# A change to a kernel

A Trainium2 kernel in raw Bass. Each change is traced through the code before it is run; then its result is given, and at the end why.

## The inputs

The reference program's inputs, by name, type and shape:

~~~text
r_dense_features: float32 [2048, 128]
ids: int32 [2048, 26]
tbl_0: float32 [12500, 128]
tbl_1: float32 [12500, 128]
tbl_2: float32 [1250, 128]
tbl_3: float32 [125000, 128]
tbl_4: float32 [1000, 128]
tbl_5: float32 [1000, 128]
tbl_6: float32 [1000, 128]
tbl_7: float32 [1250, 128]
tbl_8: float32 [1000, 128]
tbl_9: float32 [1000, 128]
tbl_10: float32 [1000, 128]
tbl_11: float32 [1000, 128]
tbl_12: float32 [1250, 128]
tbl_13: float32 [12500, 128]
tbl_14: float32 [1000, 128]
tbl_15: float32 [1250, 128]
tbl_16: float32 [1000, 128]
tbl_17: float32 [1250, 128]
tbl_18: float32 [1000, 128]
tbl_19: float32 [1000, 128]
tbl_20: float32 [12500, 128]
tbl_21: float32 [1000, 128]
tbl_22: float32 [12500, 128]
tbl_23: float32 [1250, 128]
tbl_24: float32 [12500, 128]
tbl_25: float32 [1250, 128]
W_top1: float32 [479, 512]
b_top1: float32 [512]
W_top2: float32 [512, 256]
b_top2: float32 [256]
W_top3: float32 [256, 1]
~~~

## The kernel

This version passes the check below.

~~~python
from contextlib import ExitStack
import concourse.bass as bass
from concourse import mybir
F32 = mybir.dt.float32
F32R = mybir.dt.float32r
U32 = mybir.dt.uint32
I32 = mybir.dt.int32
ACT = mybir.ActivationFunctionType
ALU = mybir.AluOpType
P = 128
NT = 26
NF = NT + 1
OH = 8
NX = NF - OH
SLOT = 32
S = P // SLOT
Q = P // S
TPP = 2
CW = TPP * P
STEPS = 8
GQ = TPP * Q // STEPS
TG = 4
NTG = -(-NX // TG)
NK = (NF - 1) // 2
WRAP = NF + NK
NOWRAP = NF - NK
KT = 3
FPK = NF // KT
KP = FPK * NK
assert OH == STEPS
SCHEDULE = []
for _k in range(STEPS):
    _tl, _at = divmod(_k, STEPS // TPP)
    SCHEDULE.append(("pick", _k))
    if _at == STEPS // TPP - 1:
        SCHEDULE += [("turn", _tl, 1), ("turn", _tl, 2)]
    SCHEDULE.append(("dots", _k))
    if _at == STEPS // TPP - 2:
        SCHEDULE += [("turn", _tl, 0)]
    if _at == STEPS // TPP - 1:
        SCHEDULE += [("turn", _tl, j) for j in range(3, NTG)]
    if _k == STEPS // 2 - 1:
        SCHEDULE.append(("mlp",))
INFLOW = [w for w in SCHEDULE if w[0] in ("pick", "turn")]
TP = len(INFLOW)
LAST_TURN = [INFLOW.index(("turn", tl, NTG - 1)) for tl in range(TPP)]
assert TP % 2 == 0
def wait_above_zero(eng, sem, count):
    if not isinstance(count, int) or count > 0:
        eng.wait_ge(sem, count)
def dlrm_tower(nc, dense, dense_cols, ids, ids_rows, gathered, picked, w1_pairs, w1_dense, b1, w2, b2, w3, z_dram,
               out):
    B, D = dense.shape
    TILES = B // P
    NP = TILES // TPP
    N1 = w1_dense.shape[1]
    N2 = w2.shape[1]
    M1 = N1 // P
    M2 = N2 // P
    MLP = M1 + M2 + 1
    V = picked[0].shape[0]
    VC = 8
    VP = V // VC
    HALF = VC // 2
    RAW = 3
    assert D == P and V == VP * VC and VP <= P and NF * NK == NF * (NF - 1) // 2
    with ExitStack() as ctx:
        def sb(name, shape, dt=F32):
            return ctx.enter_context(nc.sbuf_tensor(name, shape, dt))
        def psum(name, shape):
            return ctx.enter_context(nc.psum_tensor(name, shape, F32))
        def sem(name):
            return ctx.enter_context(nc.semaphore(name))
        ident = sb("ident", [P, P])
        idx = sb("idx", [P, TPP, NT], U32)
        x = sb("x", [P, TPP, NX, D])
        table_hl = sb("table_hl", [P, OH, VC, 2, D], F32R)
        row_id = sb("row_id", [P, VC])
        ids_b = sb("ids_b", [P, OH, CW], I32)
        onehot = sb("onehot", [P, VC, CW], F32R)
        xt = sb("xt", [P, 2, CW, SLOT])
        zs = sb("zs", [P, 2, NF, TPP, Q])
        zt = sb("zt", [P, KT + 1, CW])
        w1_sb = sb("w1_sb", [P, KT + 1, N1])
        w2_sb = sb("w2_sb", [P, M1, N2])
        w3_sb = sb("w3_sb", [P, M2])
        b1_sb = sb("b1_sb", [P, M1])
        b2_sb = sb("b2_sb", [P, M2])
        h1 = sb("h1", [P, M1, CW])
        h2 = sb("h2", [P, M2, CW])
        y_sb = sb("y_sb", [1, 2, CW])
        raw = zs[:].rearrange("p o g t q -> p (o g t q)")[0:VP, 0:RAW * VC * D].rearrange("p (r n) -> p r n", r=RAW)
        ps_t = psum("ps_t", [P, 2, TG * P])
        ps_g = psum("ps_g", [P, 2, GQ, P])
        ps_m = psum("ps_m", [P, 2, 2 * CW])
        ident_zeroed = sem("ident_zeroed")
        ident_ready = sem("ident_ready")
        pad_zeroed = sem("pad_zeroed")
        row_id_ready = sem("row_id_ready")
        raw_loaded = [sem(f"raw_loaded{i}") for i in range(RAW)]
        high_ready = sem("high_ready")
        low_ready = sem("low_ready")
        weights_loaded = sem("weights_loaded")
        ids_b_loaded = [sem(f"ids_b_loaded{i}") for i in range(2)]
        idx_loaded = [sem(f"idx_loaded{i}") for i in range(TPP)]
        dense_loaded = [sem(f"dense_loaded{i}") for i in range(TPP)]
        x_loaded = [sem(f"x_loaded{i}") for i in range(TPP)]
        onehot_made = sem("onehot_made")
        onehot_used = sem("onehot_used")
        tp_ready = sem("tp_ready")
        tp_moved = sem("tp_moved")
        dots_ready = sem("dots_ready")
        dots_moved = sem("dots_moved")
        z_stored = sem("z_stored")
        zt_loaded = sem("zt_loaded")
        mlp_ready = sem("mlp_ready")
        mlp_moved = sem("mlp_moved")
        y_stored = sem("y_stored")
        y_free = sem("y_free")
        Z_DMAS = 3 * S
        GATHERS = NX - 1
        block = ctx.enter_context(nc.Block())
        @block.sync
        def _(sp):
            def turn_pairs(u):
                src = zs[:, bass.ds(u % 2, 1)].rearrange("p o g t q -> p (o g) (t q)")
                for s in range(S):
                    at = SLOT * s
                    dst = z_dram[0:NF * WRAP, s].rearrange("(f g) q -> f g q", f=NF)
                    sp.dma_start(dst[0:NOWRAP, 1:NF], src[at:at + NOWRAP, 1:NF]).then_inc(z_stored, 16)
                    sp.dma_start(dst[NOWRAP:NF, NOWRAP + 1:NF], src[at + NOWRAP:at + NF, NOWRAP + 1:NF])\
                        .then_inc(z_stored, 16)
                    sp.dma_start(dst[NOWRAP:NF, NF:WRAP], src[at + NOWRAP:at + NF, 0:NK]).then_inc(z_stored, 16)
            def load_pairs(u):
                for k in range(KT):
                    row = FPK * k * (WRAP + 1) + 1
                    rows = z_dram[row:row + FPK * (WRAP + 1)].rearrange("(f g) s q -> f g (s q)", f=FPK)
                    sp.dma_start(zt[0:KP, k, :], rows[:, 0:NK]).then_inc(zt_loaded, 16)
                sp.dma_start(zt[:, KT, :], dense_cols[bass.ds(u, 1)].rearrange("o d n -> (o d) n"))\
                    .then_inc(zt_loaded, 16)
            def store_y(u):
                sp.wait_ge(mlp_moved, (u + 1) * MLP)
                sp.nop(nofuse=True)
                sp.dma_start(out[bass.ds(u * CW, CW)].rearrange("(o b) -> o b", o=1),
                             y_sb[:, bass.ds(u % 2, 1)].rearrange("p o n -> p (o n)")).then_inc(y_stored, 16)
                sp.wait_ge(y_stored, (u + 1) * 16)
                sp.nop(nofuse=True)
                sp.sem_inc(y_free, 1)
            def pair(u, first=False):
                sp.wait_ge(dots_moved, (u + 1) * STEPS)
                sp.nop(nofuse=True)
                turn_pairs(u)
                sp.wait_ge(z_stored, (u + 1) * (16 * Z_DMAS))
                sp.nop(nofuse=True)
                if not first:
                    sp.wait_ge(mlp_moved, (u - 1) * MLP + M1)
                    sp.nop(nofuse=True)
                load_pairs(u)
                sp.wait_ge(zt_loaded, (u + 1) * (16 * (KT + 1)))
                sp.nop(nofuse=True)
                if not first:
                    store_y(u - 1)
            sp.sem_inc(y_free, 2)
            for k in range(OH):
                if k >= RAW:
                    sp.wait_ge(low_ready, k - RAW + 1)
                sp.dma_start(raw[:, k % RAW], picked[k].rearrange("(p c) d -> p (c d)", c=VC))\
                    .then_inc(raw_loaded[k % RAW], 16)
            sp.dma_start(w1_sb[0:KP, 0:KT], w1_pairs.rearrange("(k p) n -> p k n", k=KT)).then_inc(weights_loaded, 16)
            sp.dma_start(w1_sb[:, KT], w1_dense).then_inc(weights_loaded, 16)
            sp.dma_start(w2_sb[:], w2.rearrange("(k p) n -> p k n", p=P)).then_inc(weights_loaded, 16)
            with nc.allow_non_contiguous_dma(reason="a few hundred words, once"):
                sp.dma_start(w3_sb[:], w3.rearrange("(k p) o -> p (k o)", p=P)).then_inc(weights_loaded, 16)
                sp.dma_start(b1_sb[:], b1.rearrange("(k p) -> p k", p=P)).then_inc(weights_loaded, 16)
                sp.dma_start(b2_sb[:], b2.rearrange("(k p) -> p k", p=P)).then_inc(weights_loaded, 16)
            pair(0, first=True)
            with sp.Fori(1, NP) as u:
                pair(u)
            store_y(NP - 1)
        @block.gpsimd
        def _(pool):
            def gather(tl):
                for f in range(GATHERS):
                    pool.indirect_dma_start(
                        x[:, tl, 1 + f, :], None, gathered[f][1],
                        bass.IndirectOffsetOnAxis(ap=idx[:, tl, gathered[f][0]:gathered[f][0] + 1], axis=0))\
                        .then_inc(x_loaded[tl], 16)
            nc.gpsimd.iota(row_id[:], pattern=[[1, VC]], base=0, channel_multiplier=VC,
                           allow_small_or_imprecise_dtypes=True).then_inc(row_id_ready, 1)
            nc.gpsimd.memset(ident[:], 0.0).then_inc(ident_zeroed, 1)
            nc.gpsimd.memset(xt[:, :, :, NF:SLOT], 0.0).then_inc(pad_zeroed, 1)
            pool.wait_ge(ident_zeroed, 1)
            nc.gpsimd.affine_select(out=ident[:], in_=ident[:], compare_op=ALU.not_equal, fill=1.0, base=0,
                                    pattern=[[-1, P]], channel_multiplier=1).then_inc(ident_ready, 1)
            for tl in range(TPP):
                pool.wait_ge(idx_loaded[tl], 16)
                gather(tl)
            with pool.Fori(1, NP) as u:
                for tl in range(TPP):
                    pool.wait_ge(idx_loaded[tl], (u + 1) * 16)
                    pool.nop(nofuse=True)
                    pool.wait_ge(tp_ready, (u - 1) * TP + (LAST_TURN[tl] + 1))
                    pool.nop(nofuse=True)
                    gather(tl)
        @block.tensor
        def _(pe):
            def pick(v, k, at):
                wait_above_zero(pe, tp_moved, v * TP + (at - 1))
                if isinstance(v, int) and v == 0:
                    pe.wait_ge(low_ready, k + 1)
                for c in range(VC):
                    if c % HALF == 0:
                        pe.wait_ge(onehot_made, v * (2 * OH) + (2 * k + c // HALF + 1))
                    for part in (1, 0):
                        mm = nc.tensor.matmul(ps_t[:, at % 2, 0:CW], table_hl[0:VP, k, c, part, :], onehot[0:VP, c, :],
                                              start=(c == 0 and part == 1), stop=(c == VC - 1 and part == 0))
                    if c == HALF - 1:
                        mm.then_inc(onehot_used, 1)
                mm.then_inc(tp_ready, 1)
            def turn(v, tl, j, at):
                if j == 0:
                    pe.wait_ge(dense_loaded[tl], (v + 1) * 16)
                    pe.wait_ge(x_loaded[tl], (v + 1) * (16 * GATHERS))
                wait_above_zero(pe, tp_moved, v * TP + (at - 1))
                fs = range(TG * j, min(TG * (j + 1), NX))
                for f in fs:
                    mm = nc.tensor.transpose(ps_t[:, at % 2, (f - fs[0]) * P:(f - fs[0] + 1) * P], x[:, tl, f, :],
                                             ident[:])
                mm.then_inc(tp_ready, 1)
            def dots(u, k, parity):
                if k == 0:
                    pe.wait_ge(tp_moved, (u + 1) * TP)
                wait_above_zero(pe, dots_moved, u * STEPS + (k - 1))
                for q in range(GQ):
                    a = (k * GQ + q) * S
                    mm = nc.tensor.matmul(ps_g[:, k % 2, q, 0:S * NF].rearrange("p (s f) -> p s f", s=S),
                                          xt[:, parity, a:a + S, :].rearrange("p s f -> p (s f)"),
                                          xt[:, parity, a:a + S, 0:NF], start=True, stop=True)
                mm.then_inc(dots_ready, 1)
            def mlp(u):
                pe.wait_ge(zt_loaded, (u + 1) * (16 * (KT + 1)))
                for m in range(M1):
                    wait_above_zero(pe, mlp_moved, u * MLP + max(m - 1, 0))
                    for k in range(KT + 1):
                        n = KP if k < KT else D
                        mm = nc.tensor.matmul(ps_m[:, m % 2, 0:CW], w1_sb[0:n, k, m * P:(m + 1) * P], zt[0:n, k, :],
                                              start=(k == 0), stop=(k == KT))
                    mm.then_inc(mlp_ready, 1)
                pe.wait_ge(mlp_moved, u * MLP + M1)
                for m in range(M2):
                    for k in range(M1):
                        mm = nc.tensor.matmul(ps_m[:, m % 2, 0:CW], w2_sb[:, k, m * P:(m + 1) * P], h1[:, k, :],
                                              start=(k == 0), stop=(k == M1 - 1))
                    mm.then_inc(mlp_ready, 1)
                pe.wait_ge(mlp_moved, u * MLP + (M1 + M2))
                for k in range(M2):
                    mm = nc.tensor.matmul(ps_m[0:1, 0, 0:CW], w3_sb[:, k:k + 1], h2[:, k, :],
                                          start=(k == 0), stop=(k == M2 - 1))
                mm.then_inc(mlp_ready, 1)
            def pair(u, parity, inflow=True, products=True, perceptron=True):
                at = 0
                for work in SCHEDULE:
                    if work[0] == "pick" and inflow:
                        pick(u + 1, work[1], at)
                        at += 1
                    elif work[0] == "turn" and inflow:
                        turn(u + 1, work[1], work[2], at)
                        at += 1
                    elif work[0] == "dots" and products:
                        dots(u, work[1], parity)
                    elif work[0] == "mlp" and perceptron:
                        mlp(u - 1)
            pe.wait_ge(ident_ready, 1)
            pe.wait_ge(pad_zeroed, 1)
            pair(-1, 1, products=False, perceptron=False)
            pe.wait_ge(weights_loaded, 16 * 6)
            pair(0, 0, perceptron=False)
            pair(1, 1)
            with pe.Fori(1, NP // 2 - 1) as i:
                pair(2 * i, 0)
                pair(2 * i + 1, 1)
            pair(NP - 2, 0)
            pair(NP - 1, 1, inflow=False, perceptron=False)
            mlp(NP - 2)
            mlp(NP - 1)
        @block.scalar
        def _(act):
            def load_tile(v, tl):
                t = v * TPP + tl
                act.dma_start(idx[:, tl, :],
                              ids.bitcast(U32).rearrange("(p t) f -> p t f", p=P)[:, bass.ds(t, 1)]
                              .rearrange("p o f -> p (o f)")).then_inc(idx_loaded[tl], 16)
                act.dma_start(x[:, tl, 0, :],
                              dense.rearrange("(p t) d -> p t d", p=P)[:, bass.ds(t, 1)]
                              .rearrange("p o d -> p (o d)")).then_inc(dense_loaded[tl], 16)
            def load_ids_b(v, h):
                ks = slice(h * OH // 2, (h + 1) * OH // 2)
                act.dma_start(ids_b[:, ks, :].rearrange("p k n -> p (k n)"),
                              ids_rows[bass.ds(v, 1), ks].rearrange("o k n -> o (k n)")
                              .to_broadcast([P, OH // 2 * CW])).then_inc(ids_b_loaded[h], 16)
            def move_features(v, work, at, parity, more):
                act.wait_ge(tp_ready, v * TP + (at + 1))
                if work[0] == "pick":
                    nc.scalar.copy(xt[:, parity, :, NX + work[1]], ps_t[:, at % 2, 0:CW]).then_inc(tp_moved, 1)
                    return
                tl, j = work[1:]
                n = min(TG, NX - TG * j)
                nc.scalar.copy(xt[:, parity, tl * P:(tl + 1) * P, TG * j:TG * j + n],
                               ps_t[:, at % 2, 0:n * P].rearrange("p (f b) -> p b f", f=n)).then_inc(tp_moved, 1)
                if j == NTG - 1 and more:
                    load_tile(v + 1, tl)
            def move_mlp(u, u_parity):
                for m in range(M1):
                    act.wait_ge(mlp_ready, u * MLP + (m + 1))
                    nc.scalar.activation(h1[:, m, :], ps_m[:, m % 2, 0:CW], ACT.Relu,
                                         bias=b1_sb[:, m:m + 1]).then_inc(mlp_moved, 1)
                for m in range(M2):
                    act.wait_ge(mlp_ready, u * MLP + (M1 + m + 1))
                    nc.scalar.activation(h2[:, m, :], ps_m[:, m % 2, 0:CW], ACT.Relu,
                                         bias=b2_sb[:, m:m + 1]).then_inc(mlp_moved, 1)
                act.wait_ge(mlp_ready, (u + 1) * MLP)
                act.wait_ge(y_free, u + 1)
                nc.scalar.copy(y_sb[:, u_parity, :], ps_m[0:1, 0, 0:CW]).then_inc(mlp_moved, 1)
            def pair(u, parity, perceptron=True, more=True):
                at = 0
                for work in SCHEDULE:
                    if work[0] in ("pick", "turn"):
                        if at == 0 and not (isinstance(u, int) and u < 1):
                            act.wait_ge(dots_moved, u * STEPS)
                        move_features(u + 1, work, at, parity, more)
                        at += 1
                    elif work[0] == "mlp" and perceptron:
                        move_mlp(u - 1, parity)
                    if work in (("pick", OH // 2 - 1), ("pick", OH - 1)) and more:
                        load_ids_b(u + 2, work[1] // (OH // 2))
            for tl in range(TPP):
                load_tile(0, tl)
            for h in range(2):
                load_ids_b(0, h)
            for k in range(OH):
                act.wait_ge(raw_loaded[k % RAW], 16 * (k // RAW + 1))
                nc.scalar.copy(table_hl[0:VP, k, :, 0, :], raw[:, k % RAW].rearrange("p (c d) -> p c d", c=VC))\
                    .then_inc(high_ready, 1)
            pair(-1, 0, perceptron=False)
            act.wait_ge(weights_loaded, 16 * 6)
            pair(0, 1, perceptron=False)
            pair(1, 0)
            with act.Fori(1, NP // 2 - 1) as i:
                pair(2 * i, 1)
                pair(2 * i + 1, 0)
            pair(NP - 2, 1, more=False)
            move_mlp(NP - 2, 0)
            move_mlp(NP - 1, 1)
        @block.vector
        def _(dve):
            def make_onehot(v, k):
                for c in range(VC):
                    if c == 0:
                        wait_above_zero(dve, onehot_used, v * OH + k)
                    elif c == HALF:
                        last_pick = INFLOW.index(("pick", (k - 1) % OH)) + 1
                        wait_above_zero(dve, tp_ready, v * TP + (last_pick if k > 0 else last_pick - TP))
                    last = nc.vector.tensor_scalar(onehot[0:VP, c, :], ids_b[0:VP, k, :],
                                                   row_id[0:VP, c:c + 1], None, ALU.is_equal)
                    if c % HALF == HALF - 1:
                        last.then_inc(onehot_made, 1)
            def move_dots(u, k, parity):
                dve.wait_ge(dots_ready, u * STEPS + (k + 1))
                if k == 0:
                    wait_above_zero(dve, z_stored, (u - 1) * (16 * Z_DMAS))
                tl, g = divmod(k, STEPS // TPP)
                for s in range(S):
                    rows = slice(SLOT * s, SLOT * s + NF)
                    last = nc.vector.tensor_copy(zs[rows, parity, :, tl, g * GQ:(g + 1) * GQ],
                                                 ps_g[rows, k % 2, :, s * NF:(s + 1) * NF]
                                                 .rearrange("p q g -> p g q"))
                last.then_inc(dots_moved, 1)
            def pair(u, parity, inflow=True, products=True):
                for k in range(STEPS + 1):
                    if k % (OH // 2) == 0 and k < STEPS and inflow:
                        dve.wait_ge(ids_b_loaded[k // (OH // 2)], (u + 2) * 16)
                    if k < STEPS and inflow:
                        make_onehot(u + 1, k)
                    if k >= 1 and products:
                        move_dots(u, k - 1, parity)
            dve.wait_ge(row_id_ready, 1)
            for k in range(OH):
                dve.wait_ge(high_ready, k + 1)
                nc.vector.tensor_tensor(out=table_hl[0:VP, k, :, 1, :],
                                        in0=raw[:, k % RAW].rearrange("p (c d) -> p c d", c=VC),
                                        in1=table_hl[0:VP, k, :, 0, :].bitcast(F32),
                                        op=ALU.subtract).then_inc(low_ready, 1)
            dve.wait_ge(low_ready, OH)
            pair(-1, 1, products=False)
            pair(0, 0)
            pair(1, 1)
            with dve.Fori(1, NP // 2 - 1) as i:
                pair(2 * i, 0)
                pair(2 * i + 1, 1)
            pair(NP - 2, 0)
            pair(NP - 1, 1, inflow=False)
def kernel(**inputs):
    import numpy as _np
    import concourse.bacc as _bacc
    from concourse import mybir as _mybir
    from concourse.bass_utils import run_bass_kernel_spmd as _run
    nc = _bacc.Bacc("TRN2", target_bir_lowering=False, num_devices=1)
    ids = _np.asarray(inputs["ids"])
    dense = _np.asarray(inputs["r_dense_features"])
    w1 = _np.asarray(inputs["W_top1"])
    B = ids.shape[0]
    tiles = B // P
    pairs = tiles // TPP
    rows = [inputs[f"tbl_{f}"].shape[0] for f in range(NT)]
    smallest = [f for f in range(NT) if rows[f] == min(rows)]
    picked = smallest[-OH:]
    gathered = [f for f in range(NT) if f not in picked]
    feature = [0] + [1 + t for t in gathered + picked]
    row = {}
    for i in range(NF):
        for j in range(i + 1, NF):
            row[i, j] = row[j, i] = len(row) // 2
    order = _np.array([row[feature[f], feature[(f + k) % NF]] for f in range(NF) for k in range(1, NK + 1)])
    given = {f"tbl_{f}": _np.asarray(inputs[f"tbl_{f}"]) for f in range(NT)}
    given.update({name: _np.asarray(inputs[name]) for name in ["b_top1", "W_top2", "b_top2", "W_top3"]})
    given["dense"] = dense
    given["ids"] = ids
    given["w1_pairs"] = w1[order]
    given["w1_dense"] = w1[len(row) // 2:]
    given["dense_cols"] = dense.reshape(Q, S, pairs, TPP, -1).transpose(2, 4, 1, 3, 0).reshape(pairs, -1, CW)
    given["ids_rows"] = ids[:, picked].reshape(P, pairs, TPP, OH).transpose(1, 3, 2, 0).reshape(pairs, OH, CW)
    arrays, a = {}, {}
    for name, value in given.items():
        value = _np.ascontiguousarray(value)
        arrays[f"in_{name}"] = value
        a[name] = nc.dram_tensor(f"in_{name}", value.shape, _mybir.dt.from_np(value.dtype), kind="ExternalInput").ap()
    z = nc.dram_tensor("z_scratch", (NF * (WRAP + 1) + 1, S, TPP * Q), _mybir.dt.float32, kind="Internal").ap()
    out = nc.dram_tensor("out_y", (B,), _mybir.dt.float32, kind="ExternalOutput").ap()
    dlrm_tower(nc, a["dense"], a["dense_cols"], a["ids"], a["ids_rows"], [(t, a[f"tbl_{t}"]) for t in gathered],
               [a[f"tbl_{t}"] for t in picked], a["w1_pairs"], a["w1_dense"], a["b_top1"], a["W_top2"],
               a["b_top2"], a["W_top3"], z, out)
    r = _run(nc, [arrays], core_ids=[0])
    y = r.results[0]["out_y"].reshape(pairs, S, TPP, Q)
    return _np.ascontiguousarray(y.transpose(3, 1, 0, 2)).reshape(B, 1)
~~~

## The check

Each version is built for the chip and then run in the instruction-level simulator with its race detector on. The run must end, and the outputs must be finite and agree with the reference within bounds. A version can fail by a data race, a semaphore race, a deadlock, NaN or inf, wrong values, a read of memory that it has not written, or a refusal by the build. The simulator fills memory that was never written with NaN and refuses most reads of bytes that still belong to an earlier tile.

## Change 1, to the kernel above

~~~diff
--- before.py
+++ after.py
@@ -14,6 +14,7 @@
 NX = NF - OH
 SLOT = 32
 S = P // SLOT
+SROWS = P - SLOT + NF
 Q = P // S
 TPP = 2
 CW = TPP * P
@@ -40,7 +41,11 @@
     if _at == STEPS // TPP - 1:
         SCHEDULE += [("turn", _tl, j) for j in range(3, NTG)]
     if _k == STEPS // 2 - 1:
-        SCHEDULE.append(("mlp",))
+        SCHEDULE.append(("mlp1",))
+    if _k == STEPS // 2:
+        SCHEDULE.append(("mlp2",))
+    if _k == STEPS // 2 + 1:
+        SCHEDULE.append(("mlp3",))
 INFLOW = [w for w in SCHEDULE if w[0] in ("pick", "turn")]
 TP = len(INFLOW)
 LAST_TURN = [INFLOW.index(("turn", tl, NTG - 1)) for tl in range(TPP)]
@@ -62,7 +67,6 @@
     VC = 8
     VP = V // VC
     HALF = VC // 2
-    RAW = 3
     assert D == P and V == VP * VC and VP <= P and NF * NK == NF * (NF - 1) // 2
     with ExitStack() as ctx:
         def sb(name, shape, dt=F32):
@@ -89,7 +93,7 @@
         h1 = sb("h1", [P, M1, CW])
         h2 = sb("h2", [P, M2, CW])
         y_sb = sb("y_sb", [1, 2, CW])
-        raw = zs[:].rearrange("p o g t q -> p (o g t q)")[0:VP, 0:RAW * VC * D].rearrange("p (r n) -> p r n", r=RAW)
+        raw = xt[0:VP, 1].rearrange("p b f -> p (b f)")[:, 0:OH * VC * D].rearrange("p (k n) -> p k n", k=OH)
         ps_t = psum("ps_t", [P, 2, TG * P])
         ps_g = psum("ps_g", [P, 2, GQ, P])
         ps_m = psum("ps_m", [P, 2, 2 * CW])
@@ -97,7 +101,7 @@
         ident_ready = sem("ident_ready")
         pad_zeroed = sem("pad_zeroed")
         row_id_ready = sem("row_id_ready")
-        raw_loaded = [sem(f"raw_loaded{i}") for i in range(RAW)]
+        raw_loaded = [sem(f"raw_loaded{i}") for i in range(OH)]
         high_ready = sem("high_ready")
         low_ready = sem("low_ready")
         weights_loaded = sem("weights_loaded")
@@ -110,7 +114,7 @@
         tp_ready = sem("tp_ready")
         tp_moved = sem("tp_moved")
         dots_ready = sem("dots_ready")
-        dots_moved = sem("dots_moved")
+        dots_moved = [sem(f"dots_moved{i}") for i in range(2)]
         z_stored = sem("z_stored")
         zt_loaded = sem("zt_loaded")
         mlp_ready = sem("mlp_ready")
@@ -147,8 +151,9 @@
                 sp.nop(nofuse=True)
                 sp.sem_inc(y_free, 1)
             def pair(u, first=False):
-                sp.wait_ge(dots_moved, (u + 1) * STEPS)
-                sp.nop(nofuse=True)
+                for moved in dots_moved:
+                    sp.wait_ge(moved, (u + 1) * STEPS)
+                    sp.nop(nofuse=True)
                 turn_pairs(u)
                 sp.wait_ge(z_stored, (u + 1) * (16 * Z_DMAS))
                 sp.nop(nofuse=True)
@@ -162,10 +167,7 @@
                     store_y(u - 1)
             sp.sem_inc(y_free, 2)
             for k in range(OH):
-                if k >= RAW:
-                    sp.wait_ge(low_ready, k - RAW + 1)
-                sp.dma_start(raw[:, k % RAW], picked[k].rearrange("(p c) d -> p (c d)", c=VC))\
-                    .then_inc(raw_loaded[k % RAW], 16)
+                sp.dma_start(raw[:, k], picked[k].rearrange("(p c) d -> p (c d)", c=VC)).then_inc(raw_loaded[k], 16)
             sp.dma_start(w1_sb[0:KP, 0:KT], w1_pairs.rearrange("(k p) n -> p k n", k=KT)).then_inc(weights_loaded, 16)
             sp.dma_start(w1_sb[:, KT], w1_dense).then_inc(weights_loaded, 16)
             sp.dma_start(w2_sb[:], w2.rearrange("(k p) n -> p k n", p=P)).then_inc(weights_loaded, 16)
@@ -188,7 +190,7 @@
             nc.gpsimd.iota(row_id[:], pattern=[[1, VC]], base=0, channel_multiplier=VC,
                            allow_small_or_imprecise_dtypes=True).then_inc(row_id_ready, 1)
             nc.gpsimd.memset(ident[:], 0.0).then_inc(ident_zeroed, 1)
-            nc.gpsimd.memset(xt[:, :, :, NF:SLOT], 0.0).then_inc(pad_zeroed, 1)
+            nc.gpsimd.memset(xt[:, 0, :, NF:SLOT], 0.0).then_inc(pad_zeroed, 1)
             pool.wait_ge(ident_zeroed, 1)
             nc.gpsimd.affine_select(out=ident[:], in_=ident[:], compare_op=ALU.not_equal, fill=1.0, base=0,
                                     pattern=[[-1, P]], channel_multiplier=1).then_inc(ident_ready, 1)
@@ -230,14 +232,15 @@
             def dots(u, k, parity):
                 if k == 0:
                     pe.wait_ge(tp_moved, (u + 1) * TP)
-                wait_above_zero(pe, dots_moved, u * STEPS + (k - 1))
+                for moved in dots_moved:
+                    wait_above_zero(pe, moved, u * STEPS + (k - 1))
                 for q in range(GQ):
                     a = (k * GQ + q) * S
-                    mm = nc.tensor.matmul(ps_g[:, k % 2, q, 0:S * NF].rearrange("p (s f) -> p s f", s=S),
-                                          xt[:, parity, a:a + S, :].rearrange("p s f -> p (s f)"),
+                    mm = nc.tensor.matmul(ps_g[0:SROWS, k % 2, q, 0:S * NF].rearrange("p (s f) -> p s f", s=S),
+                                          xt[:, parity, a:a + S, :].rearrange("p s f -> p (s f)")[:, 0:SROWS],
                                           xt[:, parity, a:a + S, 0:NF], start=True, stop=True)
                 mm.then_inc(dots_ready, 1)
-            def mlp(u):
+            def mlp1(u):
                 pe.wait_ge(zt_loaded, (u + 1) * (16 * (KT + 1)))
                 for m in range(M1):
                     wait_above_zero(pe, mlp_moved, u * MLP + max(m - 1, 0))
@@ -246,12 +249,14 @@
                         mm = nc.tensor.matmul(ps_m[:, m % 2, 0:CW], w1_sb[0:n, k, m * P:(m + 1) * P], zt[0:n, k, :],
                                               start=(k == 0), stop=(k == KT))
                     mm.then_inc(mlp_ready, 1)
+            def mlp2(u):
                 pe.wait_ge(mlp_moved, u * MLP + M1)
                 for m in range(M2):
                     for k in range(M1):
                         mm = nc.tensor.matmul(ps_m[:, m % 2, 0:CW], w2_sb[:, k, m * P:(m + 1) * P], h1[:, k, :],
                                               start=(k == 0), stop=(k == M1 - 1))
                     mm.then_inc(mlp_ready, 1)
+            def mlp3(u):
                 pe.wait_ge(mlp_moved, u * MLP + (M1 + M2))
                 for k in range(M2):
                     mm = nc.tensor.matmul(ps_m[0:1, 0, 0:CW], w3_sb[:, k:k + 1], h2[:, k, :],
@@ -268,10 +273,11 @@
                         at += 1
                     elif work[0] == "dots" and products:
                         dots(u, work[1], parity)
-                    elif work[0] == "mlp" and perceptron:
-                        mlp(u - 1)
+                    elif work[0] in mlp and perceptron:
+                        mlp[work[0]](u - 1)
+            mlp = {"mlp1": mlp1, "mlp2": mlp2, "mlp3": mlp3}
             pe.wait_ge(ident_ready, 1)
-            pe.wait_ge(pad_zeroed, 1)
+            pe.wait_ge(pad_zeroed, 2)
             pair(-1, 1, products=False, perceptron=False)
             pe.wait_ge(weights_loaded, 16 * 6)
             pair(0, 0, perceptron=False)
@@ -281,8 +287,10 @@
                 pair(2 * i + 1, 1)
             pair(NP - 2, 0)
             pair(NP - 1, 1, inflow=False, perceptron=False)
-            mlp(NP - 2)
-            mlp(NP - 1)
+            for u in (NP - 2, NP - 1):
+                mlp1(u)
+                mlp2(u)
+                mlp3(u)
         @block.scalar
         def _(act):
             def load_tile(v, tl):
@@ -309,51 +317,76 @@
                                ps_t[:, at % 2, 0:n * P].rearrange("p (f b) -> p b f", f=n)).then_inc(tp_moved, 1)
                 if j == NTG - 1 and more:
                     load_tile(v + 1, tl)
-            def move_mlp(u, u_parity):
+            def move_dots(u, k, parity):
+                act.wait_ge(dots_ready, u * STEPS + (k + 1))
+                if k == 0:
+                    wait_above_zero(act, z_stored, (u - 1) * (16 * Z_DMAS))
+                tl, g = divmod(k, STEPS // TPP)
+                for s in range(S // 2, S):
+                    rows = slice(SLOT * s, SLOT * s + NF)
+                    last = nc.scalar.copy(zs[rows, parity, :, tl, g * GQ:(g + 1) * GQ],
+                                          ps_g[rows, k % 2, :, s * NF:(s + 1) * NF].rearrange("p q g -> p g q"))
+                last.then_inc(dots_moved[1], 1)
+            def move_mlp1(u):
                 for m in range(M1):
                     act.wait_ge(mlp_ready, u * MLP + (m + 1))
                     nc.scalar.activation(h1[:, m, :], ps_m[:, m % 2, 0:CW], ACT.Relu,
                                          bias=b1_sb[:, m:m + 1]).then_inc(mlp_moved, 1)
+            def move_mlp2(u):
                 for m in range(M2):
                     act.wait_ge(mlp_ready, u * MLP + (M1 + m + 1))
                     nc.scalar.activation(h2[:, m, :], ps_m[:, m % 2, 0:CW], ACT.Relu,
                                          bias=b2_sb[:, m:m + 1]).then_inc(mlp_moved, 1)
+            def move_mlp3(u, parity):
                 act.wait_ge(mlp_ready, (u + 1) * MLP)
                 act.wait_ge(y_free, u + 1)
-                nc.scalar.copy(y_sb[:, u_parity, :], ps_m[0:1, 0, 0:CW]).then_inc(mlp_moved, 1)
-            def pair(u, parity, perceptron=True, more=True):
+                nc.scalar.copy(y_sb[:, parity, :], ps_m[0:1, 0, 0:CW]).then_inc(mlp_moved, 1)
+            def pair(u, parity, inflow=True, products=True, perceptron=True, more=True):
                 at = 0
                 for work in SCHEDULE:
-                    if work[0] in ("pick", "turn"):
+                    if work[0] in ("pick", "turn") and inflow:
                         if at == 0 and not (isinstance(u, int) and u < 1):
-                            act.wait_ge(dots_moved, u * STEPS)
-                        move_features(u + 1, work, at, parity, more)
+                            for moved in dots_moved:
+                                act.wait_ge(moved, u * STEPS)
+                        move_features(u + 1, work, at, 1 - parity, more)
                         at += 1
-                    elif work[0] == "mlp" and perceptron:
-                        move_mlp(u - 1, parity)
-                    if work in (("pick", OH // 2 - 1), ("pick", OH - 1)) and more:
-                        load_ids_b(u + 2, work[1] // (OH // 2))
+                        if work in (("pick", OH // 2 - 1), ("pick", OH - 1)) and more:
+                            load_ids_b(u + 2, work[1] // (OH // 2))
+                    elif work[0] == "dots" and products:
+                        move_dots(u, work[1], parity)
+                    elif work[0] == "mlp1" and perceptron:
+                        move_mlp1(u - 1)
+                    elif work[0] == "mlp2" and perceptron:
+                        move_mlp2(u - 1)
+                    elif work[0] == "mlp3" and perceptron:
+                        move_mlp3(u - 1, 1 - parity)
             for tl in range(TPP):
                 load_tile(0, tl)
             for h in range(2):
                 load_ids_b(0, h)
             for k in range(OH):
-                act.wait_ge(raw_loaded[k % RAW], 16 * (k // RAW + 1))
-                nc.scalar.copy(table_hl[0:VP, k, :, 0, :], raw[:, k % RAW].rearrange("p (c d) -> p c d", c=VC))\
+                act.wait_ge(raw_loaded[k], 16)
+                nc.scalar.copy(table_hl[0:VP, k, :, 0, :], raw[:, k].rearrange("p (c d) -> p c d", c=VC))\
                     .then_inc(high_ready, 1)
-            pair(-1, 0, perceptron=False)
+            pair(-1, 1, products=False, perceptron=False)
             act.wait_ge(weights_loaded, 16 * 6)
-            pair(0, 1, perceptron=False)
-            pair(1, 0)
+            act.wait_ge(low_ready, OH)
+            pair(0, 0, perceptron=False)
+            pair(1, 1)
             with act.Fori(1, NP // 2 - 1) as i:
-                pair(2 * i, 1)
-                pair(2 * i + 1, 0)
-            pair(NP - 2, 1, more=False)
-            move_mlp(NP - 2, 0)
-            move_mlp(NP - 1, 1)
+                pair(2 * i, 0)
+                pair(2 * i + 1, 1)
+            pair(NP - 2, 0, more=False)
+            pair(NP - 1, 1, inflow=False, perceptron=False)
+            for u, parity in ((NP - 2, 0), (NP - 1, 1)):
+                move_mlp1(u)
+                move_mlp2(u)
+                move_mlp3(u, parity)
         @block.vector
         def _(dve):
             def make_onehot(v, k):
+                if k % (OH // 2) == 0:
+                    dve.wait_ge(ids_b_loaded[k // (OH // 2)], (v + 1) * 16)
                 for c in range(VC):
                     if c == 0:
                         wait_above_zero(dve, onehot_used, v * OH + k)
@@ -369,36 +402,38 @@
                 if k == 0:
                     wait_above_zero(dve, z_stored, (u - 1) * (16 * Z_DMAS))
                 tl, g = divmod(k, STEPS // TPP)
-                for s in range(S):
+                for s in range(S // 2):
                     rows = slice(SLOT * s, SLOT * s + NF)
                     last = nc.vector.tensor_copy(zs[rows, parity, :, tl, g * GQ:(g + 1) * GQ],
                                                  ps_g[rows, k % 2, :, s * NF:(s + 1) * NF]
                                                  .rearrange("p q g -> p g q"))
-                last.then_inc(dots_moved, 1)
-            def pair(u, parity, inflow=True, products=True):
-                for k in range(STEPS + 1):
-                    if k % (OH // 2) == 0 and k < STEPS and inflow:
-                        dve.wait_ge(ids_b_loaded[k // (OH // 2)], (u + 2) * 16)
-                    if k < STEPS and inflow:
-                        make_onehot(u + 1, k)
-                    if k >= 1 and products:
-                        move_dots(u, k - 1, parity)
+                last.then_inc(dots_moved[0], 1)
+            def split(k):
+                dve.wait_ge(high_ready, k + 1)
+                nc.vector.tensor_tensor(out=table_hl[0:VP, k, :, 1, :],
+                                        in0=raw[:, k].rearrange("p (c d) -> p c d", c=VC),
+                                        in1=table_hl[0:VP, k, :, 0, :].bitcast(F32),
+                                        op=ALU.subtract).then_inc(low_ready, 1)
+            def pair(u, parity, inflow=True, more=True):
+                for k in range(STEPS):
+                    ahead, kk = divmod(k + 1, OH)
+                    if more if ahead else inflow:
+                        make_onehot(u + 1 + ahead, kk)
+                    move_dots(u, k, parity)
             dve.wait_ge(row_id_ready, 1)
             for k in range(OH):
-                dve.wait_ge(high_ready, k + 1)
-                nc.vector.tensor_tensor(out=table_hl[0:VP, k, :, 1, :],
-                                        in0=raw[:, k % RAW].rearrange("p (c d) -> p c d", c=VC),
-                                        in1=table_hl[0:VP, k, :, 0, :].bitcast(F32),
-                                        op=ALU.subtract).then_inc(low_ready, 1)
+                split(k)
+                make_onehot(0, k)
             dve.wait_ge(low_ready, OH)
-            pair(-1, 1, products=False)
+            nc.vector.memset(xt[:, 1, :, NF:SLOT], 0.0).then_inc(pad_zeroed, 1)
+            make_onehot(1, 0)
             pair(0, 0)
             pair(1, 1)
             with dve.Fori(1, NP // 2 - 1) as i:
                 pair(2 * i, 0)
                 pair(2 * i + 1, 1)
-            pair(NP - 2, 0)
-            pair(NP - 1, 1, inflow=False)
+            pair(NP - 2, 0, more=False)
+            pair(NP - 1, 1, inflow=False, more=False)
 def kernel(**inputs):
     import numpy as _np
     import concourse.bacc as _bacc
~~~

### Trace

1. The diff in order.
 - `SROWS = P - SLOT + NF` = 128 - 32 + 27 = 123.
 - SCHEDULE: "mlp" becomes "mlp1", "mlp2", "mlp3" after steps 3, 4 and 5.
 - `RAW` goes; `raw` becomes a view of `xt[0:VP, 1]` with OH = 8 slices; `raw_loaded` has 8 semaphores.
 - `dots_moved` becomes a list of two, for DVE and ACT.
 - SP: `pair` waits on both; the raw loads lose their `low_ready` wait.
 - Pool: the pad memset covers only `xt[:, 0, ...]`.
 - PE: `dots` waits on both and writes `ps_g[0:SROWS]`; mlp is split; `pad_zeroed` is awaited at 2.
 - ACT: takes half of `move_dots`; parities are renamed; a `low_ready` wait is added; move_mlp is split.
 - DVE: the `ids_b_loaded` wait moves into `make_onehot`; one-hots run a step ahead; the prologue interleaves `split(k)` and `make_onehot(0, k)`, then the memset of `xt[:, 1]` pads.

2. Shape of `raw`. `xt[0:VP, 1]` has free size CW*SLOT = 256*32 = 8192. OH*VC*D = 8*8*128 = 8192. The slice fits exactly and splits into 8 slices of 1024, matching the (p c) d layout of one picked table. Closed by the sizes.

3. Does anything write `xt[:, 1]` while `raw` is live? Pool's memset now touches only index 0. ACT's first pair is `pair(-1, 1, ...)` and passes `1 - parity` = 0 to `move_features`, so batch 0 goes to index 0. Index 1 is first overwritten by ACT in `pair(0, 0)`, after `act.wait_ge(low_ready, OH)`, which means all eight subtracts have read `raw`. The DVE memset of the index 1 pads follows `dve.wait_ge(low_ready, OH)`. ACT's own raw reads are each answered by a `high_ready` that the subtract awaited. No overlap is left open.

4. `raw_loaded[k]`: one DMA, one increment of 16, one wait at 16 each. This is the full count that the Trainium skill's DMA page asks for. Closed.

5. The matmul with SROWS: lhsT `[128, 123]`, output `ps_g[0:123, k % 2, q, 0:108]`. Moving columns are S*NF = 108. The highest rows read are 96..122, within 123. Each quadrant read starts at 0, 32, 64 or 96. Legal.

6. Do ACT and DVE collide on `ps_g`? DVE reads rows 0-26 and 32-58, ACT rows 64-90 and 96-122, in the same bank at perhaps the same time. The Trainium skill's PSUM page states that different quadrants of one bank may be accessed together. `dots` of step k waits both semaphores at u*8 + k - 1, so the banks of k - 2 are emptied by both engines before reuse. The question closes.

7. Now `pad_zeroed`. The writers are Pool, `memset(xt[:, 0, :, NF:SLOT], 0.0).then_inc(pad_zeroed, 1)`, and DVE, `memset(xt[:, 1, :, NF:SLOT], 0.0).then_inc(pad_zeroed, 1)`. The one waiter is PE: `pe.wait_ge(pad_zeroed, 2)`. A value of 2 needs both increments, so the wait is unambiguous. Its position matters: it stands before `pair(-1, 1, products=False, perceptron=False)`, hence before every PE pick. Question: what must DVE have passed before its memset?

8. The DVE prologue by hand, in queue order.
 - `dve.wait_ge(row_id_ready, 1)`: met by Pool's iota.
 - k = 0: `split(0)` waits `high_ready` >= 1, met by ACT after `raw_loaded[0]`.
 - `make_onehot(0, 0)`: k % 4 == 0, so `ids_b_loaded[0]` >= 16; ACT issued that load before its copies, so it is met. At c = 0, `wait_above_zero(dve, onehot_used, 0)` emits nothing. At c = 4, the count is last_pick - TP for pick 7, at most 0, so nothing. `onehot_made` reaches 2.
 - k = 1: `split(1)` waits `high_ready` >= 2; met.
 - `make_onehot(0, 1)`: at c = 0, v*OH + k = 0*8 + 1 = 1, so `dve.wait_ge(onehot_used, 1)`.

9. Who raises `onehot_used`? Only PE's `pick`: `if c == HALF - 1: mm.then_inc(onehot_used, 1)`. The first such instruction is in `pick(0, 0, 0)`, reached from PE's `pair(-1, ...)`. No prologue `sem_inc` seeds it; SP seeds only `y_free`.

10. PE by hand: `pe.wait_ge(ident_ready, 1)` is met by Pool's affine_select. `pe.wait_ge(pad_zeroed, 2)`: Pool has given 1. The second comes from DVE, whose memset stands behind `make_onehot(0, 1)` to `make_onehot(0, 7)` in its stream and behind `dve.wait_ge(low_ready, OH)`. DVE stands at `onehot_used` >= 1 with value 0, and PE stands at `pad_zeroed` >= 2 with value 1. Each waits for the other.

11. Can anything let the DVE memset pass the earlier wait? The wait and the memset are in one DVE program; the Trainium skill's PSUM page calls the VectorE queue strict FIFO, and the wait blocks the stream. Can PE run a pick before its `pad_zeroed` wait? The page on TensorE gives a reorder window only for weight loads, and in any case `pair(-1, ...)` is programmed after the wait. The cycle holds on every schedule.

12. Remaining engines: ACT finishes its eight copies (they need only `raw_loaded`), enters `pair(-1, ...)` and stops at `tp_ready` >= 1. Pool gathers batch 0, then waits on its second `idx_loaded`. SP loads tables and weights and stops at `dots_moved[0]` >= 8. No one of them raises `onehot_used`, or `pad_zeroed` a second time.

13. Could another fault come sooner? Before the stop the run holds raw and weight loads, copies, two subtracts, one set of one-hots, id and dense loads, gathers and Pool's iota, memsets and affine_select. Their buffers are separate or ordered as in steps 3 and 4. In the build, `mlp` is assigned before `pair` is called, and `pair` on DVE has both `inflow` and `more`. `divmod(k + 1, OH)` gives ahead = 1 only at k = 7, and `make_onehot(1, 0)` before the loop supplies the step that is skipped. These pieces are consistent.

14. Weighing: one fault is certain on every schedule, the cycle between PE's `pad_zeroed` wait at 2 and DVE's `onehot_used` wait at 1, met in the prologue before any matmul. The forecast is a hang or deadlock.

Verdict before the run: it deadlocks (chance of passing: 2 in 100).

### Result

The version deadlocked.

~~~text
DeadlockException: Deadlock detected!
simulate(): machine quiescent with 22 timeline(s) still parked — deadlock:
  core 0 I-2657: parked on SemWait { wait: SyncWait { sync_type: semaphore, id: 125, ant_name: Some("tp_ready"), wait_mode: sem_ge_imm, wait_value: Some(1), wait_reg: None }, receive_overhead_ns: 8 }
  core 0 I-3386: parked on SemWait { wait: SyncWait { sync_type: semaphore, id: 124, ant_name: Some("onehot_used"), wait_mode: sem_ge_imm, wait_value: Some(1), wait_reg: None }, receive_overhead_ns: 7 }
[cut]
~~~

## Trying a fix

Step 10 found this fault. Entry I-3386, `onehot_used` at 1, fits DVE in `make_onehot(0, 1)`. Entry I-2657, `tp_ready` at 1, is likely ACT starving behind it, as step 12 predicts. PE's `pad_zeroed` wait at 2 would be among the entries cut. PE must reach its picks with only Pool's increment and take DVE's before `dots`.

~~~diff
--- before.py
+++ after.py
@@ -278,6 +278,7 @@
             mlp = {"mlp1": mlp1, "mlp2": mlp2, "mlp3": mlp3}
             pe.wait_ge(ident_ready, 1)
+            pe.wait_ge(pad_zeroed, 1)
+            pair(-1, 1, products=False, perceptron=False)
             pe.wait_ge(pad_zeroed, 2)
-            pair(-1, 1, products=False, perceptron=False)
             pe.wait_ge(weights_loaded, 16 * 6)
             pair(0, 0, perceptron=False)
~~~

`pair(-1, ...)` on PE issues no `dots`, so it needs no pads; its picks free DVE to reach the memset. The wait at 2 then stands before the first `dots` and before any batch 1 pick. DVE's increment cannot disturb the wait at 1, because `onehot_used` orders it after that wait. The remaining risk is a second fault in the steady loop, where two engines share `ps_g` and `zs`; their counts and parities agree on paper. Chance of passing: 87 in 100.

The patched version passed the check.

The run confirms that the prologue no longer stops and that no second fault was hidden behind it in the simulator; the patched version was not run on a chip. The patch cures the fault and gives up no part of the change. "PE must reach its picks with only Pool's increment" is too strong: the picks read no pads, so the wait at 1 could go and the wait at 2 alone would do. Placing PE's entry among the cut ones was a guess, though the code supports it.

## Why change 1 failed

The rule is in the code: an in-order queue cannot pass its own wait, so an increment behind a wait cannot help to answer it. Before the change Pool alone zeroed the pads of both halves of `xt`, and its memset stood behind no wait at all, so PE could ask for it before any pick. The first instruction that needs the zeros of a pad column is in `dots` of `pair(0, 0)`. A chip would hang too, since each wait needs an increment that sits behind the other.

The trace in hindsight. The forecast before the first run was right, and steps 8 to 10 decided it.

Step 7 holds: the code puts the PE wait before every PE pick. Step 3 errs in "Index 1 is first overwritten by ACT": DVE's pad memset comes first, since it stands before `make_onehot(1, 0)`, which PE needs for its first batch 1 pick. The step's conclusion stands, because that memset follows `dve.wait_ge(low_ready, OH)`. Step 12 is loose in "its second `idx_loaded`": both tiles of batch 0 would be gathered, and Pool then stops in its `Fori` on `idx_loaded[0]` >= 32, which is the second count of that semaphore but the third such wait in Pool's stream.

The patched version settles the doubts of steps 2, 3, 5 and 6 for the simulator only.

To carry over. When a change adds or moves an increment so that it stands behind waits that another engine must answer, check that this other engine does not await that increment, directly or through a third engine, before the work that answers them.
